# A change to a kernel

A Trainium2 kernel in raw Bass. Each change is traced through the code before it is run; then its result is given, and at the end why.

## The inputs

From the reference program:

~~~python
kernel_name = 'mk_xattn_seq_d4_seqx_r8_bd66a8'
~~~

The reference program's inputs, by name, type and shape:

~~~text
x: float32 [2, 256, 256]
ctx_2048: float32 [2, 512, 256]
mask_BxS2_ik0: int32 [2, 512]
mask_BxS2_bf1: bool [2, 512]
L0_xattn_q_w: float32 [256, 256]
L0_xattn_q_b: float32 [256]
L0_xattn_kv_w: float32 [256, 512]
L0_xattn_kv_b: float32 [512]
L0_xattn_out_w: float32 [256, 256]
L0_xattn_out_b: float32 [256]
L0_xattn_postnorm_w: float32 [256]
L0_xattn_mlp_w1: float32 [256, 1024]
L0_xattn_mlp_b1: float32 [1024]
L0_xattn_mlp_w2: float32 [1024, 256]
L0_xattn_mlp_b2: float32 [256]
L1_xattn_ln1_scale: float32 [256]
L1_xattn_ln1_offset: float32 [256]
L1_xattn_wq1: float32 [256, 2048]
L1_xattn_bq1: float32 [2048]
L1_xattn_wk1: float32 [256, 2048]
L1_xattn_bk1: float32 [2048]
L1_xattn_wv1: float32 [256, 2048]
L1_xattn_bv1: float32 [2048]
L1_xattn_wo1: float32 [2048, 256]
L1_xattn_bo1: float32 [256]
L1_xattn_bias_k1: float32 [1, 1, 16, 128]
L1_xattn_bias_v1: float32 [1, 1, 16, 128]
L1_xattn_ln2_scale: float32 [256]
L1_xattn_ln2_offset: float32 [256]
L1_xattn_wq2: float32 [256, 2048]
L1_xattn_bq2: float32 [2048]
L1_xattn_wk2: float32 [256, 2048]
L1_xattn_bk2: float32 [2048]
L1_xattn_wv2: float32 [256, 2048]
L1_xattn_bv2: float32 [2048]
L1_xattn_wo2: float32 [2048, 256]
L1_xattn_bo2: float32 [256]
L1_xattn_bias_k2: float32 [1, 1, 16, 128]
L1_xattn_bias_v2: float32 [1, 1, 16, 128]
L1_xattn_ln_mlp_scale: float32 [256]
L1_xattn_ln_mlp_offset: float32 [256]
L1_xattn_w_fc1: float32 [256, 1024]
L1_xattn_b_fc1: float32 [1024]
L1_xattn_w_fc2: float32 [1024, 256]
L1_xattn_b_fc2: float32 [256]
L2_xattn_Wq: float32 [256, 256]
L2_xattn_Wk: float32 [256, 256]
L2_xattn_Wv: float32 [256, 256]
L2_xattn_Wo: float32 [256, 256]
L2_xattn_ln_gamma: float32 [256]
L2_xattn_ln_beta: float32 [256]
L2_xattn_gate: float32 [1]
L3_xattn_ln1_w: float32 [256]
L3_xattn_ln1_b: float32 [256]
L3_xattn_q_w: float32 [256, 256]
L3_xattn_q_b: float32 [256]
L3_xattn_k_w: float32 [256, 256]
L3_xattn_k_b: float32 [256]
L3_xattn_v_w: float32 [256, 256]
L3_xattn_v_b: float32 [256]
L3_xattn_cproj_w: float32 [256, 256]
L3_xattn_cproj_b: float32 [256]
L3_xattn_ln2_w: float32 [256]
L3_xattn_ln2_b: float32 [256]
L3_xattn_fc_w: float32 [256, 1024]
L3_xattn_fc_b: float32 [1024]
L3_xattn_proj_w: float32 [1024, 256]
L3_xattn_proj_b: float32 [256]
~~~

## The kernel

This version passes the check below. Parts that the changes do not touch are left out, as marked.

~~~python
from contextlib import ExitStack
import numpy as np
from concourse import mybir
F32 = mybir.dt.float32
F32R = mybir.dt.float32r
I32 = mybir.dt.int32
U8 = mybir.dt.uint8
ALU = mybir.AluOpType
ACT = mybir.ActivationFunctionType
AX = mybir.AxisListType
P = 128
B = 2
Q = 256
S = 512
D = 256
KT = D // P
ROWS = B * Q
RT = ROWS // P
CT = B * S // P
H = 16
DN = D // H
# ... lines 22 to 24 left out
PAIRS = H // 2
# ... lines 26 to 28 left out
def raw(ap):
    return ap.bitcast(F32)
class Ring:
    def __init__(self, banks, sem, name):
        self.banks = banks
        self.n = len(banks)
        self.full = sem(f"{name}_full")
        self.hi_done = sem(f"{name}_hi_done")
        self.free = [sem(f"{name}_free{i}") for i in range(self.n)]
    def bank(self, job):
        return self.banks[job % self.n]
    def wait_bank(self, pe, job):
        if job >= self.n:
            pe.wait_ge(self.free[job % self.n], job // self.n)
    def wait_evacuated(self, engine, job):
        engine.wait_ge(self.free[job % self.n], job // self.n + 1)
    def freed_by(self, job):
        return self.free[job % self.n]
# ... lines 47 to 57 left out
        self.engine, self.done, self.count = engine, done, 0
# ... lines 59 to 62 left out
def row_statistics(nc, link, rows, tiles, stats, moments, shifted, eps, centred):
    for t in range(tiles):
        last = nc.vector.bn_stats(stats[:, t, :], rows[:, t, :])
# ... lines 66 to 68 left out
        last = nc.vector.bn_aggr(moments[:, t, :], stats[:, t, :])
        if t == tiles - 1:
            link(last)
    if not centred:
        link(nc.vector.tensor_tensor(shifted[:, 0:tiles], moments[:, 0:tiles, 0], moments[:, 0:tiles, 0], ALU.mult))
        link(nc.vector.tensor_tensor(shifted[:, 0:tiles], shifted[:, 0:tiles], moments[:, 0:tiles, 1], ALU.add))
        return nc.vector.tensor_scalar(shifted[:, 0:tiles], shifted[:, 0:tiles], eps, None, ALU.add)
    return nc.vector.tensor_scalar(shifted[:, 0:tiles], moments[:, 0:tiles, 1], eps, None, ALU.add)
class Phase:
# ... lines 78 to 93 left out
    def sem(self, name):
        self.sems.append(self.nc.alloc_semaphore(f"{self.name}_{name}"))
        return self.sems[-1]
    def ring(self, banks):
        return Ring(banks, self.sem, "ring")
    def block(self):
        return self.ctx.enter_context(self.nc.Block())
def transpose_context(nc, io, keep):
    with Phase(nc, "prep") as ph:
        ctx_rows = ph.sb("ctx_rows", [P, CT, D])
        ring = ph.ring(ph.psum(4))
        loaded, cleared, ident_ready = ph.sem("loaded"), ph.sem("cleared"), ph.sem("ident_ready")
# ... lines 106 to 129 left out
        def _(act):
            for job, (to, _, kt, t0) in enumerate(jobs):
                act.wait_ge(ring.full, job + 1)
                nc.scalar.copy(to[0][:, kt, t0 * P:t0 * P + 512], ring.bank(job)[:, :]).then_inc(ring.hi_done, 1)
        @block.vector
        def _(dve):
            for job, (to, _, kt, t0) in enumerate(jobs):
                dve.wait_ge(ring.hi_done, job + 1)
                nc.vector.tensor_tensor(to[1][:, kt, t0 * P:t0 * P + 512], ring.bank(job)[:, :],
                                        raw(to[0][:, kt, t0 * P:t0 * P + 512]), ALU.subtract).then_inc(ring.freed_by(job), 1)
def narrow_attention(nc, io, keep, cfg):
    name, nk, queries, sources = cfg["name"], cfg["nk"], cfg["queries"], cfg["keys"]
    nkt = nk // P
    extra = nk - S
    quads = H // 4
    units = B * quads
    OCTETS = B * KT
    with Phase(nc, name) as ph:
        w_qkv = ph.sb("w_qkv", [P, 2, 3, 512], F32R)
        w_out = ph.sb("w_out", [P, 2, 2, 512], F32R)
        bias = ph.sb("bias", [P, 8])
        out_bias = ph.sb("out_bias", [P, D])
        gate = ph.sb("gate", [P, 1])
        q_parts = ph.sb("q_parts", [P, 2, KT, ROWS], F32R)
        qT = [q_parts[:, part, :, :] for part in range(2)]
        kT_at = nc.sbuf_base
        assert kT_at % 32 == 0
        kT = ph.hilo("kT", [P, KT, B * nk])
        v = ph.sb("v", [P, B * nkt, H * 32])
        k_stack = [ph.sb("k_stack", [P, 4, nk], F32R),
                   w_qkv[:, :, :, :].rearrange("p s i n -> p (s i n)")[:, 0:4 * nk].rearrange("p (t n) -> p t n", t=4)]
        q_stack = [ph.sb(f"q_stack{i}", [P, 2, 4, Q], F32R) for i in range(2)]
# ... lines 162 to 168 stand in the diff
        if cfg["bias_values"]:
            wide_parts = [nc.alloc_sbuf_tensor_at(f"{name}_wide_wo{i}", [P, heads, D], F32, offset=at)
                          for i, (heads, at) in enumerate(((2 * KT * B * nk // D, kT_at), (2 * KT * ROWS // D, keep["latT_at"])))]
            wide_at = [(i, h) for i, part in enumerate(wide_parts) for h in range(part.shape[1])]
            def wide_wo(at):
                return wide_parts[wide_at[at][0]][:, wide_at[at][1], :]
            wide_cols = ph.sb("wide_cols", [P, 2, 4, H])
            spread = ph.sb("spread", [P, 2, H, 32])
            wide_loaded, cols_loaded, spread_clear, spread_ready = ph.sem("wide_loaded"), ph.sem("cols_loaded"), ph.sem("spread_clear"), ph.sem("spread_ready")
        mask_raw = flat[0:1, 5 * 512:5 * 512 + B * S].bitcast(cfg["mask_dtype"])[:, 0:B * S]
        neg_max, row_sum, inverse = (ph.sb(n, [P, small_slots]) for n in ("neg_max", "row_sum", "inverse"))
        attended = [ph.sb("attended_hi", [P, quads, ROWS], F32R), q_parts[:, :, :, :].rearrange("p s k n -> p (s k) n")]
        mask_row = attended[0][0:1, :, :].rearrange("o k n -> o (k n)")[:, 0:B * nk].rearrange("o (b n) -> o b n", b=B)
        slot_width = -(-nk // 512) * 512
# ... lines 183 to 189 stand in the diff
        mask_dram = nc.dram_tensor(f"{name}_mask_dram", [1, B, nk], F32).ap()
        written = [ph.sem(f"written{o}") for o in range(OCTETS)]
        loaded, small_loaded = [ph.sem(f"loaded{i}") for i in range(5)], ph.sem("small_loaded")
        bias_loaded, mask_loaded, mask_written = ph.sem("bias_loaded"), ph.sem("mask_loaded"), ph.sem("mask_written")
        w_hi, w_lo = ph.sem("w_hi"), ph.sem("w_lo")
        zeroed, padding_set, mask_ready, gate_ready = ph.sem("zeroed"), ph.sem("padding_set"), ph.sem("mask_ready"), ph.sem("gate_ready")
        cleared = [ph.sem(f"cleared{i}") for i in range(2)]
        stack_loaded = [ph.sem(f"stack_loaded{i}") for i in range(2)]
        scores_full, max_done, exp_done = ph.sem("scores_full"), ph.sem("max_done"), ph.sem("exp_done")
        inverse_done, normed, dve_done, bias_ready = ph.sem("inverse_done"), ph.sem("normed"), ph.sem("dve_done"), ph.sem("bias_ready")
# ... lines 200 to 204 left out
        key_jobs = {(mt, b): [("k", mt, b, c0, n) for c0, n in ([(0, S)] + ([(S, extra)] if extra else []))]
                    for mt in range(KT) for b in range(B)}
        front = ["rows"] * (KT if cfg["rows"] else 0) + key_jobs[0, 0] + [("q", 0)] + key_jobs[1, 0] + [("q", 1)] + \
                key_jobs[0, 1] + key_jobs[1, 1]
        parts = NormParts(ph, cfg["lnp"]) if cfg["rows"] else None
        v_jobs = [(b, 2 * i) for b in range(B) for i in range(nkt // 2)]
        v0 = len(front)
        u0 = v0 + len(v_jobs)
        tj = 2 * nkt // 4
        HEADS = units * 4
        def key_source(part, kt, b, c0, n):
            src, per = (sources[0], S) if c0 < S else (sources[1], extra)
# ... lines 217 to 233 stand in the diff
        o0 = u0 + len(order)
        by_act = lambda g, c: c % 2 == 0
        unit_copies = lambda unit: [job_of["T", 4 * unit + j, c] for j in range(4) for c in range(tj)]
        @block.sync
        def _(sp):
            for i in WEIGHTS:
                sp.dma_start(stage[:, i, :], io[cfg["w"]][:, i, :]).then_inc(loaded[i], 16)
                if i == WEIGHTS[0]:
                    sp.dma_start(bias[:, :], io[cfg["bias"]]).then_inc(bias_loaded, 16)
# ... lines 243 to 249 left out
            if cfg["bias_values"]:
                for i in range(2):
                    sp.dma_start(wide_cols[:, i, :, :], io[f"L1_cols{i + 1}"]).then_inc(cols_loaded, 16)
            def write(o):
                b, kt = divmod(o, KT)
                ring.wait_evacuated(sp, front.index(key_jobs[kt, b][-1]))
                for c, part in enumerate(K_PARTS):
                    heads = k_dram[o, :, :, c, :].rearrange("h r n -> (h r) n")
                    sp.dma_start(heads, raw(kT[part][:, kt, b * nk:(b + 1) * nk])).then_inc(written[o], 16)
                if o == 0:
                    sp.wait_ge(mask_ready, 1)
                    sp.dma_start(mask_dram, raw(mask_row[:, :, :])).then_inc(mask_written, 16)
                ring.wait_evacuated(sp, front.index(("q", kt)))
                for c, part in enumerate(Q_PARTS):
                    heads = q_dram[o, :, :, c, :].rearrange("h r n -> (h r) n")
                    sp.dma_start(heads, raw(qT[part][:, kt, b * Q:(b + 1) * Q])).then_inc(written[o], 16)
            for o in range(OCTETS):
# ... lines 267 to 277 left out
                for a in range(2):
                    row = 64 * a + 48
                    sp.dma_start(raw(k_stack[r][row:row + 1, :, :]),
                                 mask_dram[0:1, b:b + 1, :].broadcast_to([1, 4, nk])).then_inc(stack_loaded[r], 16)
                sp.wait_ge(written[o], 96)
                for a in range(2):
                    rows = slice(64 * a, 64 * a + 48)
                    sp.dma_start(raw(k_stack[r][rows, :, :]), k_dram[o, a:8:2, :, :, :].rearrange("t r c n -> (r c) t n")).then_inc(stack_loaded[r], 16)
                    sp.dma_start(raw(q_stack[r][rows, a, :, :]), q_dram[o, a:8:2, :, :, :].rearrange("t r c n -> (r c) t n")).then_inc(stack_loaded[r], 16)
                if o == 1 and cfg["bias_values"]:
# ... lines 288 to 291 left out
                    for part, to in enumerate(wide_parts):
                        n0 = wide_at.index((part, 0))
                        for i in range(2):
                            h0, h1 = max(n0 - i * H, 0), min(n0 + to.shape[1] - i * H, H)
                            if h0 < h1:
                                sp.dma_start(to[:, h0 + i * H - n0:h1 + i * H - n0, :], rows[i][:, h0:h1, :]).then_inc(wide_loaded, 16)
        stack_dmas = 6
        @block.gpsimd
        def _(pool):
# ... lines 301 to 303 left out
            if extra:
                nc.gpsimd.memset(raw(mask_row[:, :, S:nk]), 0.0).then_inc(padding_set, 1)
            pool.wait_ge(mask_ready, 1)
            for r in range(2):
                if r:
                    padding = v[:, :, :].rearrange("p t (h d) -> p t h d", d=32)[:, :, :, DN:32]
                    nc.gpsimd.memset(padding, 0.0).then_inc(padding_set, 1)
                    if cfg["bias_values"]:
                        nc.gpsimd.memset(spread[:, :, :, :], 0.0).then_inc(spread_clear, 1)
                nc.gpsimd.memset(raw(q_stack[r][:, :, :, :]), 0.0).then_inc(zeroed, 1)
                pool.wait_ge(zeroed, r + 1)
                for a in range(2):
                    nc.gpsimd.memset(raw(q_stack[r][64 * a + 32:64 * a + 64, a, :, :]), 1.0).then_inc(cleared[r], 1)
# ... lines 317 to 319 left out
                nc.gpsimd.memset(raw(k_stack[r][:, :, :]), 0.0).then_inc(cleared[r], 1)
# ... lines 321 to 326 left out
        def _(pe):
            for job, item in enumerate(front):
                if item == "rows":
                    if job == parts.first:
# ... lines 331 to 335 left out
                if kind == "q" and parts:
                    for back in range(KT):
                        ring.wait_evacuated(pe, parts.first + back)
# ... lines 339 to 345 left out
                last.then_inc(ring.full, 1)
            for i, (b, t0) in enumerate(v_jobs):
                job = v0 + i
                pe.wait_ge(w_lo, 3)
                ring.wait_bank(pe, job)
                for t in range(2):
                    for kt in range(KT):
                        last = product3(nc, ring.bank(job)[:, t * D:(t + 1) * D],
# ... lines 354 to 370 stand in the diff
                for c in range(tj):
                    job = job_of["T", g, c]
                    ring.wait_bank(pe, job)
                    for i in range(4):
                        qt, kt = divmod(4 * c + i, nkt)
# ... lines 376 to 395 stand in the diff
                    octet, e = divmod(g, 8)
                    r = octet % 2
                    if e == 0:
                        pe.wait_ge(stack_loaded[r], 16 * stack_dmas * (octet // 2 + 1))
                    for qt in range(2):
                        m = 2 * g + qt
                        if m >= score_slots:
                            pe.wait_ge(exp_done, m - score_slots + 1)
                        for c0, n in [(0, S)] + ([(S, extra)] if extra else []):
                            last = nc.tensor.matmul(slot_scores(m)[:, c0:c0 + n], q_stack[r][:, e % 2, e // 2, qt * P:(qt + 1) * P],
# ... lines 406 to 428 stand in the diff
        def projected(item):
            if item[0] == "q":
                return [t[:, item[1], :] for t in qT], ROWS, item[1]
            kind, mt, b, c0, n = item
            return [t[:, mt, b * nk + c0:b * nk + c0 + n] for t in kT], n, 2 + mt
        @block.scalar
        def _(act):
            load_table(nc, keep, ACT.Exp)
# ... lines 437 to 444 left out
            for job, item in enumerate(front):
# ... lines 446 to 449 left out
                nc.scalar.activation(out[0], ring.bank(job)[:, 0:n], ACT.Identity,
                                     bias=bias[:, column:column + 1]).then_inc(ring.hi_done, 1)
            for i in WEIGHTS[3:]:
                act.wait_ge(loaded[i], 16)
                nc.scalar.copy(w[0][i], stage[:, i, :]).then_inc(w_hi, 1)
            act.wait_ge(small_loaded, 32)
            if cfg["gated"]:
                nc.scalar.activation(gate[:, :], gate[:, :], ACT.Tanh).then_inc(gate_ready, 1)
            act.wait_ge(padding_set, 2 if extra else 1)
            for i, (b, t0) in enumerate(v_jobs):
                job = v0 + i
                act.wait_ge(ring.full, job + 1)
                for t in range(2):
                    last = nc.scalar.copy(v[:, b * nkt + t0 + t, :].rearrange("p (h d) -> p h d", h=H)[:, :, 0:DN],
# ... lines 464 to 490 stand in the diff
                        small = m % small_slots
                        act.wait_ge(max_done, m + 1)
                        if m >= probs_slots:
                            act.wait_ge(ring.full, job_of["T", (m - probs_slots) // 2, tj - 1] + 1)
                        nc.scalar.activation(probs[:, m % probs_slots, :], slot_scores(m), ACT.Exp,
                                             bias=neg_max[:, small:small + 1],
                                             accum_out=row_sum[:, small:small + 1]).then_inc(exp_done, 1)
                if g >= LAG:
                    evacuate(g - LAG)
            high_v(units - 1)
        @block.vector
        def _(dve):
            link = Chain(dve, dve_done)
            if parts:
                norm_link = Chain(dve, parts.dve_done)
                parts.normalise(nc, dve, norm_link, keep["x"], 1e-5, True)
                if parts.plain:
                    parts.split(nc, dve, norm_link, ring, queries)
            for n, i in enumerate(WEIGHTS[:3]):
                dve.wait_ge(w_hi, n + 1)
                nc.vector.scalar_tensor_tensor(w[1][i], stage[:, i, :], 1.0 if i else cfg["scale"], raw(w[0][i]),
                                               ALU.mult, ALU.subtract).then_inc(w_lo, 1)
                if n == 0:
                    dve.wait_ge(bias_loaded, 16)
                    nc.vector.tensor_scalar(bias[:, 0:2], bias[:, 0:2], cfg["scale"], None, ALU.mult).then_inc(bias_ready, 1)
# ... lines 516 to 518 left out
                    nc.vector.tensor_scalar(mask_row[0:1, :, 0:S], mask_raw[0:1, :].rearrange("o (b s) -> o b s", b=B), 0.0, MASKED,
# ... lines 520 to 523 left out
            def low(job, nth, out, col, n):
                dve.wait_ge(ring.hi_done, nth + 1)
                nc.vector.scalar_tensor_tensor(out[1], ring.bank(job)[:, 0:n], bias[:, col:col + 1], raw(out[0]),
                                               ALU.add, ALU.subtract).then_inc(ring.freed_by(job), 1)
            for job, item in enumerate(front):
# ... lines 529 to 531 left out
                low(job, job, out, column, n)
            for n, i in enumerate(WEIGHTS[3:], 3):
                dve.wait_ge(w_hi, n + 1)
                nc.vector.tensor_tensor(w[1][i], stage[:, i, :], raw(w[0][i]), ALU.subtract).then_inc(w_lo, 1)
            if cfg["bias_values"]:
                dve.wait_ge(cols_loaded, 32)
                dve.wait_ge(spread_clear, 1)
                for i in range(2):
                    for c in range(4):
                        last = nc.vector.tensor_tensor(spread[:, i, c:H:4, c], wide_cols[:, i, 3, c:H:4],
                                                       wide_cols[:, i, 2, c:H:4], ALU.subtract)
                last.then_inc(spread_ready, 1)
            def low_v(unit):
                if unit == 0:
# ... lines 546 to 552 stand in the diff
                    for m in (2 * g, 2 * g + 1):
                        small = m % small_slots
                        dve.wait_ge(scores_full, m + 1)
                        nc.vector.tensor_reduce(neg_max[:, small:small + 1], slot_scores(m), AX.X, ALU.max,
                                                negate=True).then_inc(max_done, 1)
                if 1 <= g <= HEADS:
                    dve.wait_ge(exp_done, 2 * g)
                    small = (2 * g - 2) % small_slots
                    if 2 * g - 2 >= small_slots:
                        dve.wait_ge(normed, 2 * g - small_slots)
                    sums = row_sum[:, small:small + 2]
                    if cfg["nan_if_masked"] and (g - 1) % H == 0:
                        link(nc.vector.tensor_scalar(spoiled[:, :], neg_max[:, small:small + 2], -MASKED, 0.0, ALU.mult, ALU.mult))
                        link(nc.vector.tensor_tensor(spoiled[:, :], spoiled[:, :], sums, ALU.add))
# ... lines 567 to 580 stand in the diff
            for t in range(RT):
                last = nc.vector.tensor_tensor(keep["x"][:, t, :] if cfg["in_place"] else keep["sum"][:, t, :],
                                               keep["x"][:, t, :], out_bias[:, :], ALU.add)
            link(last)
            low_v(units - 1)
            for t in range(RT):
                job = o0 + t
                rows = (keep["x"] if cfg["in_place"] else keep["sum"])[:, t, :]
                dve.wait_ge(ring.full, job + 1)
                nc.vector.scalar_tensor_tensor(rows, ring.bank(job)[:, 0:D], gate[:, 0:1] if cfg["gated"] else 1.0, rows,
                                               ALU.mult, ALU.add).then_inc(ring.freed_by(job), 1)
class NormParts:
    def __init__(self, ph, lnp, tiles=RT, first=0, tag="", place=None):
        sb = place or ph.sb
        self.lnp, self.tiles, self.first = lnp, tiles, first
        self.jobs = [(kt, 4 * g) for kt in range(KT) for g in range(tiles // 4)]
        self.plain = lnp is None
        if self.plain:
            self.whole = sb(tag + "whole", [P, KT, tiles * P])
            self.dve_done = ph.sem(tag + "norm_step")
            return
        self.normed = sb(tag + "normed", [P, tiles, D])
# ... lines 603 to 606 left out
        self.cols_loaded, self.power_set = ph.sem(tag + "cols_loaded"), ph.sem(tag + "power_set")
        self.shifted_ready, self.rstd_ready, self.normed_ready = ph.sem(tag + "shifted_ready"), ph.sem(tag + "rstd_ready"), ph.sem(tag + "normed_ready")
        self.dve_done = ph.sem(tag + "norm_step")
# ... lines 610 to 625 left out
    def apply(self, nc, dve, rows, centred):
# ... lines 627 to 629 left out
        for t in range(self.tiles):
            mean = self.moments[:, t, 0:1] if centred else 0.0
            last = nc.vector.tensor_scalar(self.normed[:, t, :], rows[:, t, :], mean, self.rstd[:, t:t + 1],
                                           ALU.subtract, ALU.mult)
# ... lines 634 to 637 left out
    def transpose(self, nc, pe, ring, keep):
# ... lines 639 to 641 left out
        for job, (kt, t0) in enumerate(self.jobs, self.first):
# ... lines 643 to 647 left out
    def scale(self, nc, act, ring):
        if not self.plain:
            act.wait_ge(self.cols_loaded, 16)
        for job, (kt, t0) in enumerate(self.jobs, self.first):
            act.wait_ge(ring.full, job + 1)
            if self.plain:
                nc.scalar.copy(self.whole[:, kt, t0 * P:t0 * P + 512], ring.bank(job)[:, :]).then_inc(ring.hi_done, 1)
                continue
            nc.scalar.activation(self.whole[:, kt, t0 * P:t0 * P + 512], ring.bank(job)[:, :], ACT.Identity,
                                 bias=self.scale_shift[:, 2 + kt:3 + kt],
                                 scale=self.scale_shift[:, kt:kt + 1]).then_inc(ring.hi_done, 1)
    def split(self, nc, dve, link, ring, out):
        for job, (kt, t0) in enumerate(self.jobs, self.first):
            hi, lo, whole = (t[:, kt, t0 * P:t0 * P + 512] for t in (*out, self.whole))
            dve.wait_ge(ring.hi_done, job + 1)
            link(nc.vector.tensor_copy(hi, whole))
            nc.vector.tensor_tensor(lo, whole, raw(hi), ALU.subtract).then_inc(ring.freed_by(job), 1)
def mlp(nc, io, keep, cfg):
    with Phase(nc, cfg["name"]) as ph:
# ... lines 667 to 670 left out
        b2 = ph.sb("b2", [P, D])
# ... lines 672 to 675 left out
        if cfg["context"]:
            context = NormParts(ph, cfg["context_lnp"], CT, first=KT + FT, tag="context_")
            context_rows, context_loaded = ph.sb("context_rows", [P, CT, D]), ph.sem("context_loaded")
        ring = ph.ring(ph.psum(4))
        loaded = [ph.sem(f"loaded{i}") for i in range(4)]
        small_loaded, w_hi, w_lo = ph.sem("small_loaded"), ph.sem("w_hi"), ph.sem("w_lo")
# ... lines 682 to 693 left out
        def _(sp):
# ... lines 695 to 705 left out
            if cfg["out"] is not None:
# ... lines 707 to 711 left out
        def _(pool):
            if fold:
                nc.gpsimd.memset(fold.spread[:, :, :, :], 0.0).then_inc(fold.clear, 1)
# ... lines 715 to 718 left out
        def _(pe):
# ... lines 720 to 737 left out
            for t in range(RT):
# ... lines 739 to 744 left out
                for f in range(FT):
                    if t == 0:
                        ring.wait_evacuated(pe, up0 + f)
                    last = product3(nc, ring.bank(job)[:, 0:D], [x[:, f, t * P:(t + 1) * P] for x in hidden],
# ... lines 749 to 751 left out
        def _(act):
            load_table(nc, keep, cfg["gelu"])
            for i in range(8):
                act.wait_ge(loaded[i // 2], 16)
                nc.scalar.copy(w[0][:, i, :], stage[:, i, :]).then_inc(w_hi, 1)
# ... lines 757 to 759 left out
            for m in range(FT):
# ... lines 761 to 764 left out
                nc.scalar.activation(activated[:, m % 4, :], ring.bank(job)[:, :], cfg["gelu"],
                                     bias=b1[:, m:m + 1]).then_inc(ring.hi_done, 1)
            if cfg["context"]:
                context.scale(nc, act, ring)
            if fold:
                act.wait_ge(ring.full, fold_job + 1)
                nc.scalar.copy(fold.rows[:, :], ring.bank(fold_job)[:, :]).then_inc(ring.freed_by(fold_job), 1)
                act.wait_ge(ring.full, turn_job + 1)
                nc.scalar.copy(keep["folded"][:, :, :, :].rearrange("p i k (j c) -> p (i k) j c", c=4),
                               ring.bank(turn_job)[:, :].rearrange("p (x j r) -> p x j r", x=2 * KT, r=32)[:, :, :, 0:4]
                               ).then_inc(ring.freed_by(turn_job), 1)
        @block.vector
        def _(dve):
            link = Chain(dve, parts.dve_done)
            parts.normalise(nc, dve, link, rows, cfg["eps"], cfg["centred"])
            for i in range(8):
                dve.wait_ge(w_hi, i + 1)
                nc.vector.tensor_tensor(w[1][:, i, :], stage[:, i, :], raw(w[0][:, i, :]), ALU.subtract).then_inc(w_lo, 1)
# ... lines 783 to 785 left out
            for t in range(RT):
                last = nc.vector.tensor_tensor(keep["x"][:, t, :], keep["x"][:, t, :], b2[:, :], ALU.add)
            link(last)
            for m in range(FT):
                job = up0 + m
                dve.wait_ge(ring.hi_done, up0 + m + 1)
                link(nc.vector.tensor_copy(hidden[0][:, m, :], activated[:, m % 4, :]))
                nc.vector.tensor_tensor(hidden[1][:, m, :], activated[:, m % 4, :], raw(hidden[0][:, m, :]),
                                        ALU.subtract).then_inc(ring.freed_by(job), 1)
# ... lines 795 to 804 left out
            for t in range(RT):
                job = down_job(t)
                dve.wait_ge(ring.full, job + 1)
                nc.vector.tensor_tensor(keep["x"][:, t, :], ring.bank(job)[:, 0:D], keep["x"][:, t, :],
                                        ALU.add).then_inc(ring.freed_by(job), 1)
class BiasKeyFold:
    def __init__(self, ph):
        self.wq = [ph.sb(f"fold_wq{i}", [P, H, D]) for i in range(2)]
        self.cols = [ph.sb(f"fold_cols{i}", [P, 4, H]) for i in range(2)]
        self.spread = ph.sb("fold_spread", [P, 2, H, 32])
        self.rows = ph.sb("fold_rows", [P, 2 * D])
        self.loaded = [ph.sem(f"fold_loaded{i}") for i in range(2)]
        self.cols_loaded, self.clear, self.ready = ph.sem("fold_cols_loaded"), ph.sem("fold_clear"), ph.sem("fold_ready")
# ... lines 818 to 823 left out
    def spread_keys(self, nc, dve):
        dve.wait_ge(self.cols_loaded, 32)
        dve.wait_ge(self.clear, 1)
        for i in range(2):
            for c in range(4):
                last = nc.vector.tensor_copy(self.spread[:, i, c:H:4, c], self.cols[i][:, 1, c:H:4])
        last.then_inc(self.ready, 1)
    def multiply(self, nc, pe, bank):
        pe.wait_ge(self.ready, 1)
        for i in range(2):
            pe.wait_ge(self.loaded[i], 16)
            for c in range(4):
                for j in range(4):
                    h = 4 * j + c
                    last = nc.tensor.matmul(bank[32 * j:32 * j + 32, i * D:(i + 1) * D], self.spread[:, i, h, :],
# ... lines 839 to 844 left out
def wide_attentions(nc, io, keep, audT):
# ... lines 846 to 848 left out
    UN = 2 * B
    GL = PAIRS * UN
    SK = S // P
# ... lines 852 to 865 left out
    with Phase(nc, name) as ph:
        stage = [ph.sb(f"stage{j}", [P, 2048]) for j in range(2)]
        w = [ph.hilo(f"w{j}", [P, 1536]) for j in range(2)]
        wo = [ph.hilo(f"wo{j}", [P, 2, D]) for j in range(2)]
        q = [ph.hilo(f"q{j}", [P, 2, ROWS]) for j in range(2)]
        k = [audT, ph.hilo("k1", [P, 2, B * S])]
        v = [ph.hilo(f"v{j}", [P, CT, 2 * DW]) for j in range(2)]
        cols = [ph.sb(f"cols{i}", [P, 4, H]) for i in range(LAYERS)]
        bk = [ph.sb(f"bk{i}", [P, H]) for i in range(LAYERS)]
        out_bias = [ph.sb(f"out_bias{i}", [P, D]) for i in range(LAYERS)]
        bias_product = [ph.sb(f"bias_product{i}", [P, H]) for i in range(LAYERS)]
        probs = ph.sb("probs", [P, 2, 2, S])
        probsT = [ph.hilo(f"probsT{j}", [P, 2 * SK * P]) for j in range(2)]
        attended = [ph.hilo(f"attended{j}", [P, Q]) for j in range(2)]
# ... lines 880 to 893 left out
        job_of, n = {}, 0
# ... lines 895 to 897 left out
        for layer in range(LAYERS):
# ... lines 899 to 902 left out
            for gl in range(GL + 1):
                g = layer * GL + gl
                p, u = divmod(g, UN)
# ... lines 906 to 909 left out
                if gl < GL:
# ... lines 911 to 913 left out
                    if context_job(layer, gl) is not None:
                        job_of["context", context_job(layer, gl)] = n
                        n += 1
                if gl == GL:
                    job_of["bias", layer] = n
                    n += 1
                if gl:
                    job_of["V", g - 1] = n
# ... lines 922 to 924 left out
        parts = [NormParts(ph, f"L1_ln{i + 1}p", first=job_of["norm0", i], tag=f"of{i}_",
# ... lines 926 to 931 left out
        context_rows = [parts[1].normed[:, t, :] for t in range(4)] + \
                       [parts[1].whole[:, :, :].rearrange("p k n -> p (k n)")[:, t * D:(t + 1) * D] for t in range(4)]
        context_loaded, context_whole = ph.sem("context_loaded"), ph.sem("context_whole")
        ones = ph.sb("ones", [P, P])
        banks = ph.psum(4)
        scores = ph.ctx.enter_context(nc.psum_tensor(f"{name}_scores", [P, 2, S], F32))
        sums = ph.ctx.enter_context(nc.psum_tensor(f"{name}_sums", [P, RT, D], F32))
        ring = ph.ring(banks)
        loaded, small_loaded = [ph.sem(f"loaded{j}") for j in range(2)], ph.sem("small_loaded")
        pool_done, w_ready, wo_ready = ph.sem("pool_done"), ph.sem("w_ready"), ph.sem("wo_ready")
        cols_scaled, out_done, scores_full = ph.sem("cols_scaled"), ph.sem("out_done"), ph.sem("scores_full")
        max_done, exp_done, normed, dve_done = ph.sem("max_done"), ph.sem("exp_done"), ph.sem("normed"), ph.sem("dve_done")
        bias_scored = ph.sem("bias_scored")
        sums_full, sums_free = ph.sem("sums_full"), ph.sem("sums_free")
        first_loaded = [ph.sem(f"first_loaded{c}") for c in range(4)]
        first_hi, first_lo, ones_set = ph.sem("first_hi"), ph.sem("first_lo"), ph.sem("ones_set")
        block = ph.block()
        FIRST_ORDER = (1, 2, 0, 3)
        def unit(g):
            p, u = divmod(g, UN)
            return p % 2, u // B, u % B, 2 * (p % PAIRS) + u // B
        @block.sync
        def _(sp):
# ... lines 955 to 963 left out
            for p in range(1, ALL):
# ... lines 965 to 969 left out
                if p == PAIRS + 2:
# ... lines 971 to 974 left out
                    for half, to in enumerate((parts[1].normed[:, :, :], parts[1].whole[:, :, :].rearrange("p k (t n) -> p (k t) n", n=D))):
                        sp.dma_start(to, io["ctx_2048"].rearrange("b (t p) d -> p (b t) d", p=P)[:, 4 * half:4 * half + 4, :]).then_inc(context_loaded, 16)
        @block.gpsimd
        def _(pool):
# ... lines 979 to 983 left out
            for p in range(ALL):
# ... lines 985 to 987 left out
                if p:
# ... lines 989 to 993 left out
                    nc.gpsimd.tensor_tensor(w[j][1][:, :], stage[j][:, 0:1536], raw(w[j][0][:, :]),
                                            ALU.subtract).then_inc(w_ready, 1)
# ... lines 996 to 1004 left out
                nc.gpsimd.tensor_tensor(wo[j][1][:, :, :].rearrange("p h n -> p (h n)"), part,
                                        raw(wo[j][0][:, :, :]).rearrange("p h n -> p (h n)"), ALU.subtract).then_inc(wo_ready, 1)
        @block.tensor
        def _(pe):
            def project(p, item):
# ... lines 1010 to 1012 left out
                for t in range(2 if item[0] == "v" else 1):
                    for kt in range(KT):
# ... lines 1015 to 1017 left out
                        elif item[0] == "k":
                            out = ring.bank(job)[:, :]
                            lhs = both(wk, np.s_[:, kt, item[1] * DW:(item[1] + 1) * DW])
                            rhs = both(keep["ctxT"], np.s_[:, kt, item[2] * S:(item[2] + 1) * S])
# ... lines 1022 to 1036 left out
            def score(g):
                j, hh, b, h = unit(g)
                if g:
                    pe.wait_ge(exp_done, 3 * g - 1)
                for qt in range(2):
                    at = b * Q + qt * P
                    last = product3(nc, scores[:, qt, :], both(q[j], np.s_[:, hh, at:at + P]),
                                    both(k[j], np.s_[:, hh, b * S:(b + 1) * S]), True, True)
# ... lines 1045 to 1054 left out
            def product_v(g):
                j, hh, b, h = unit(g)
                job = job_of["V", g]
                if hh == 0:
                    for t in range(b * SK, (b + 1) * SK, 2):
                        ring.wait_evacuated(pe, job_of[g // UN, ("v", t)])
                ring.wait_evacuated(pe, job_of["T", g, 0])
                ring.wait_evacuated(pe, job_of["T", g, 1])
                ring.wait_bank(pe, job)
                for kt in range(SK):
                    weights = [t[:, :].rearrange("p (q k n) -> p q k n", q=2, k=SK)[:, :, kt, :] for t in probsT[g % 2]]
                    last = product3(nc, ring.bank(job)[:, 0:Q], both(v[j], np.s_[:, b * SK + kt, hh * DW:(hh + 1) * DW]),
                                    weights, kt == 0, kt == SK - 1)
                last.then_inc(ring.full, 1)
            def output(g):
                j, hh, b, h = unit(g)
                pe.wait_ge(wo_ready, g // UN + 1)
                ring.wait_evacuated(pe, job_of["V", g])
                if g % GL == 0 and g:
                    pe.wait_ge(sums_free, g // GL)
                for qt in range(2):
                    last = product3(nc, sums[:, b * 2 + qt, :], both(attended[g % 2], np.s_[:, qt * P:(qt + 1) * P]),
                                    both(wo[j], np.s_[:, hh, :]), h == 0 and qt == 0, False, loose=True)
                last.then_inc(out_done, 1)
            def bias_probabilities(layer):
                job = job_of["bias", layer]
# ... lines 1081 to 1084 left out
            def bias_products(layer):
                ring.wait_evacuated(pe, job_of["bias", layer])
                for t in range(RT):
                    last = nc.tensor.matmul(sums[:, t, :], bias_probsT[:, t * P:(t + 1) * P], keep["bias_values"][:, layer, :],
# ... lines 1089 to 1158 left out
        def _(act):
            load_table(nc, keep, ACT.Exp)
            def high(job, out, column, n=512):
                act.wait_ge(ring.full, job + 1)
                source = ring.bank(job)[:, 0:n]
                if column is None:
                    nc.scalar.copy(out, source).then_inc(ring.hi_done, 1)
                else:
                    nc.scalar.activation(out, source, ACT.Identity, bias=column).then_inc(ring.hi_done, 1)
# ... lines 1168 to 1174 left out
            for layer in range(LAYERS):
# ... lines 1176 to 1185 left out
                for what, by in (("bias_scores", scale), ("neg_bias_scores", -scale)):
                    last = nc.scalar.mul(keep[what][:, :, :].rearrange("p t h -> p (t h)"), ring.bank(job)[:, 0:RT * H], by)
                    last.then_inc(bias_scored if by > 0 else ring.freed_by(job), 1)
                high(job_of[p0, QS[1]], destination(p0, QS[1])[0], bias_of(p0, QS[1]))
                for gl in range(GL + 1):
# ... lines 1191 to 1195 left out
                    if gl < GL:
# ... lines 1197 to 1203 left out
                        if context_job(layer, gl) is not None:
# ... lines 1205 to 1211 left out
                            nc.scalar.activation(context.whole[part], ring.bank(job_of["context", i])[:, :], ACT.Identity,
                                                 bias=context.scale_shift[:, 2 + kt:3 + kt],
                                                 scale=context.scale_shift[:, kt:kt + 1]).then_inc(context_whole, 1)
                            act.wait_ge(context_whole, i + 1)
                            nc.scalar.copy(audT[0][part], context.whole[part]).then_inc(ring.hi_done, 1)
                    else:
                        job = job_of["bias", layer]
                        act.wait_ge(ring.full, job + 1)
                        nc.scalar.copy(bias_probsT[:, :], ring.bank(job)[:, :]).then_inc(ring.freed_by(job), 1)
# ... lines 1221 to 1224 left out
        def _(dve):
            link = Chain(dve, dve_done)
            highs = [0]
            def low(job, out, column, n=512):
                highs[0] += 1
                dve.wait_ge(ring.hi_done, highs[0])
                source = ring.bank(job)[:, 0:n]
                if column is None:
                    nc.vector.tensor_tensor(out[1], source, raw(out[0]), ALU.subtract).then_inc(ring.freed_by(job), 1)
                else:
                    nc.vector.scalar_tensor_tensor(out[1], source, column, raw(out[0]), ALU.add,
                                                   ALU.subtract).then_inc(ring.freed_by(job), 1)
            def low_weights(n, c):
                dve.wait_ge(first_hi, n)
                part = np.s_[:, c * 512:(c + 1) * 512]
                nc.vector.scalar_tensor_tensor(w[0][1][part], stage[0][part], 1.0 if c else scale, raw(w[0][0][part]),
                                               ALU.mult, ALU.subtract).then_inc(first_lo, 1)
            def split_norm(layer):
                norm = parts[layer]
                for job, (kt, t0) in enumerate(norm.jobs, norm.first):
                    highs[0] += 1
                    hi, lo, whole = (t[:, kt, t0 * P:t0 * P + 512] for t in (*keep["hT"], norm.whole))
                    dve.wait_ge(ring.hi_done, highs[0])
                    link(nc.vector.tensor_copy(hi, whole))
                    nc.vector.tensor_tensor(lo, whole, raw(hi), ALU.subtract).then_inc(ring.freed_by(job), 1)
            def context_step(gl):
# ... lines 1251 to 1256 left out
                if gl == CONTEXT_MOMENTS:
# ... lines 1258 to 1260 left out
                    nc.vector.tensor_scalar(context.shifted[:, :], context.moments[:, :, 1], 1e-5, None,
                                            ALU.add).then_inc(context.shifted_ready, 1)
# ... lines 1263 to 1269 left out
            for layer in range(LAYERS):
# ... lines 1271 to 1305 left out
                for gl in range(GL + 1):
# ... lines 1307 to 1309 left out
                    if gl < GL:
# ... lines 1311 to 1315 left out
                        nc.vector.tensor_tensor(bias_shifted[:, s, :], keep["bias_scores"][:, 2 * b:2 * b + 2, h], neg_max[:, s, :],
                                                ALU.add).then_inc(max_done, 1)
# ... lines 1318 to 1320 left out
                    if gl < GL:
# ... lines 1322 to 1330 left out
                        if context_job(layer, gl) is not None:
# ... lines 1332 to 1335 left out
                            dve.wait_ge(ring.hi_done, highs[0])
                            nc.vector.tensor_tensor(audT[1][part], context.whole[part], raw(audT[0][part]),
                                                    ALU.subtract).then_inc(ring.freed_by(job_of["context", i]), 1)
# ... lines 1339 to 1355 left out
        keep = {"x": sb("x_rows", [P, RT, D]), "sum": sb("sum_rows", [P, RT, D]), "ident": sb("ident", [P, P]), "nowhere": sb("nowhere", [P, 1]),
                "bias_scores": sb("bias_scores", [P, RT, H]), "neg_bias_scores": sb("neg_bias_scores", [P, RT, H]),
                "bias_values": sb("bias_values", [P, 2, D]), "folded": sb("folded", [P, 2, KT, H])}
# ... lines 1359 to 1367 left out
        mlp(nc, io, keep, dict(name="L0m", rows="sum", lnp="L0_lnp", eps=1e-6, centred=False, w="L0_wm", b1="L0_b1", b2="L0_b2",
                               gelu=ACT.Gelu_apprx_tanh, out=None, fold=True, context=None))
# ... lines 1370 to 1380 left out
        mlp(nc, io, keep, dict(name="L3m", rows="x", lnp="L3_ln2p", eps=1e-5, centred=True, w="L3_wm", b1="L3_b1", b2="L3_b2",
                               gelu=ACT.Gelu_apprx_tanh, out="out", fold=False, context=None))
# ... lines 1383 to 1441 left out
~~~

## The check

Each version is built for the chip and then run in the instruction-level simulator with its race detector on. The run must end, and the outputs must be finite and agree with the reference within bounds. A version can fail by a data race, a semaphore race, a deadlock, NaN or inf, wrong values, a read of memory that it has not written, or a refusal by the build. The simulator fills memory that was never written with NaN and refuses most reads of bytes that still belong to an earlier tile.

## Change 1, to the kernel above

~~~diff
--- before.py
+++ after.py
@@ -162,7 +162,8 @@
         score_slots, probs_slots, small_slots = (4, 8, 8) if nk == S else (2, 6, 8)
         probs = ph.sb("probs", [P, probs_slots, nk])
         spoiled = ph.sb("spoiled", [P, 2])
-        TSLOTS = 5
+        PIECES = 3 if nk == S else 2
+        TSLOTS = 4 + PIECES
         probsT = ph.sb("probsT", [P, TSLOTS, 2 * nkt * P])
         flat = probsT[:, :, :].rearrange("p s n -> p (s n)")
         stage = flat[:, 0:5 * 512].rearrange("p (i n) -> p i n", i=5)
@@ -183,7 +184,9 @@
         score_banks = score_slots * slot_width // 512
         banks = ph.psum(8 - score_banks)
         scores = ph.ctx.enter_context(nc.psum_tensor(f"{name}_scores", [P, score_slots, slot_width], F32))
+        values_bank = banks.pop()
         ring = ph.ring(banks)
+        values_full, values_high, values_done = ph.sem("values_full"), ph.sem("values_high"), ph.sem("values_done")
         q_dram = nc.dram_tensor(f"{name}_q_dram", [OCTETS, 8, DN, 3, Q], F32).ap()
         k_dram = nc.dram_tensor(f"{name}_k_dram", [OCTETS, 8, DN, 3, nk], F32).ap()
         Q_PARTS, K_PARTS = (0, 1, 0), (0, 0, 1)
@@ -217,17 +220,18 @@
             at = b * per + (c0 if c0 < S else c0 - S)
             return src[part][:, kt, at:at + n]
         LAG = 3 if nk == S else 2
-        def product_before(t):
-            return t // 4 - 1 if t % 4 == 1 and t >= 4 else None
-        BIAS_UNIT = 2
+        def piece_beside(t):
+            return divmod(t - 5, 4) if t >= 5 and (t - 5) % 4 < PIECES else None
+        def last_piece(t):
+            return piece_beside(t) is not None and piece_beside(t)[1] == PIECES - 1
+        def bias_beside(t):
+            return t - 14 if cfg["bias_values"] and t in (14, 15) else None
+        values = values_bank[:, 0:Q]
         order = []
         for t in range(HEADS):
-            if product_before(t) is not None:
-                order.append(("V", product_before(t), 0))
-                if cfg["bias_values"] and product_before(t) == BIAS_UNIT:
-                    order.append(("B", 0, 0))
             order += [("T", t, c) for c in range(tj)]
-        order.append(("V", units - 1, 0))
+            if bias_beside(t) is not None:
+                order.append(("B", bias_beside(t), 0))
         def slot_scores(m):
             return scores[:, m % score_slots, 0:nk]
         job_of = {what: u0 + i for i, what in enumerate(order)}
@@ -354,17 +358,16 @@
                                         [key_source(part, kt, b, (t0 + t) * P, P) for part in range(2)],
                                         [t_[:, kt, :] for t_ in wv], kt == 0, kt == KT - 1)
                 last.then_inc(ring.full, 1)
-            def values_of_bias():
-                job = job_of["B", 0, 0]
+            def values_of_bias(i):
+                job = job_of["B", i, 0]
                 pe.wait_ge(spread_ready, 1)
                 pe.wait_ge(wide_loaded, 16 * 3)
                 ring.wait_bank(pe, job)
-                for i in range(2):
-                    for c in range(4):
-                        for j in range(4):
-                            h = 4 * j + c
-                            last = nc.tensor.matmul(ring.bank(job)[32 * j:32 * j + 32, i * D:(i + 1) * D], spread[:, i, h, :],
-                                                    wide_wo(i * H + h), start=c == 0, stop=c == 3)
+                for c in range(4):
+                    for j in range(4):
+                        h = 4 * j + c
+                        last = nc.tensor.matmul(ring.bank(job)[32 * j:32 * j + 32, 0:D], spread[:, i, h, :],
+                                                wide_wo(i * H + h), start=c == 0, stop=c == 3)
                 last.then_inc(ring.full, 1)
             def transpose_head(g):
                 pe.wait_ge(normed, 2 * g + 2)
@@ -376,20 +379,22 @@
                         last = nc.tensor.transpose(ring.bank(job)[:, i * P:(i + 1) * P],
                                                    probs[:, (2 * g + qt) % probs_slots, kt * P:(kt + 1) * P], keep["ident"][:, :])
                     last.then_inc(ring.full, 1)
-            def product_v(unit):
-                job = job_of["V", unit, 0]
-                ring.wait_bank(pe, job)
+            def product_v(unit, first=0, end=PIECES):
                 b, quad = divmod(unit, quads)
-                for back in range(ring.n):
-                    ring.wait_evacuated(pe, unit_copies(unit)[-1 - back])
-                for kt in range(nkt):
+                if first == 0:
+                    if unit:
+                        pe.wait_ge(values_done, unit)
+                    for back in range(ring.n):
+                        ring.wait_evacuated(pe, unit_copies(unit)[-1 - back])
+                for kt in range(first * nkt // PIECES, end * nkt // PIECES):
                     for j in range(4):
                         g = 4 * unit + j
                         moving = probsT[:, g % TSLOTS, :].rearrange("p (t k n) -> p t k n", t=2, k=nkt)[:, :, kt, :]
-                        last = nc.tensor.matmul(ring.bank(job)[32 * j:32 * j + 32, 0:Q],
+                        last = nc.tensor.matmul(values[32 * j:32 * j + 32, :],
                                                 v[:, b * nkt + kt, 32 * (4 * quad + j):32 * (4 * quad + j) + 32],
                                                 moving, start=kt == 0, stop=kt == nkt - 1)
-                last.then_inc(ring.full, 1)
+                if end == PIECES:
+                    last.then_inc(values_full, 1)
             for g in range(HEADS + LAG):
                 t = g - LAG
                 if g < HEADS:
@@ -406,23 +411,24 @@
                                                     k_stack[r][:, e // 2, c0:c0 + n], start=True, stop=True)
                         last.then_inc(scores_full, 1)
                 if t >= 0:
-                    if product_before(t) is not None:
-                        product_v(product_before(t))
-                        if cfg["bias_values"] and product_before(t) == BIAS_UNIT:
-                            values_of_bias()
+                    if piece_beside(t) is not None:
+                        unit, piece = piece_beside(t)
+                        product_v(unit, piece, piece + 1)
                     transpose_head(t)
+                    if bias_beside(t) is not None:
+                        values_of_bias(bias_beside(t))
             product_v(units - 1)
             pe.wait_ge(w_lo, 5)
             for t in range(RT):
                 job, own = o0 + t, quads * (t // 2 + 1) - 1
                 if t == 0:
-                    ring.wait_evacuated(pe, job_of["V", own, 0])
+                    pe.wait_ge(values_done, own + 1)
                 if t == 2:
-                    ring.wait_evacuated(pe, job_of["V", own - 1, 0])
+                    pe.wait_ge(values_done, own)
                 ring.wait_bank(pe, job)
                 for quad in range(quads):
                     if t == 2 and quad == quads - 1:
-                        ring.wait_evacuated(pe, job_of["V", own, 0])
+                        pe.wait_ge(values_done, own + 1)
                     last = product3(nc, ring.bank(job)[:, 0:D], [x[:, quad, t * P:(t + 1) * P] for x in attended],
                                     [x[:, quad, :] for x in wo], quad == 0, quad == quads - 1)
                 last.then_inc(ring.full, 1)
@@ -464,27 +470,25 @@
                                           ring.bank(job)[:, t * D:(t + 1) * D].rearrange("p (h d) -> p h d", h=H))
                 last.then_inc(ring.freed_by(job), 1)
             def evacuate(t):
-                if product_before(t) is not None:
-                    high_v(product_before(t))
-                    if cfg["bias_values"] and product_before(t) == BIAS_UNIT:
-                        job = job_of["B", 0, 0]
-                        act.wait_ge(ring.full, job + 1)
-                        nc.scalar.copy(keep["bias_values"][:, :, :].rearrange("h i n -> h (i n)"),
-                                       ring.bank(job)[:, :]).then_inc(ring.freed_by(job), 1)
                 for c in range(tj):
                     if by_act(t, c):
                         job = job_of["T", t, c]
                         act.wait_ge(ring.full, job + 1)
                         nc.scalar.copy(probsT[:, t % TSLOTS, c * 512:(c + 1) * 512],
                                        ring.bank(job)[:, :]).then_inc(ring.freed_by(job), 1)
+                if last_piece(t):
+                    high_v(piece_beside(t)[0])
+                if bias_beside(t) is not None:
+                    job = job_of["B", bias_beside(t), 0]
+                    act.wait_ge(ring.full, job + 1)
+                    nc.scalar.copy(keep["bias_values"][:, bias_beside(t), :], ring.bank(job)[:, 0:D]).then_inc(ring.freed_by(job), 1)
             def high_v(unit):
                 if unit == 0:
                     act.wait_ge(mask_written, 16)
-                job = job_of["V", unit, 0]
                 b, quad = divmod(unit, quads)
-                act.wait_ge(ring.full, job + 1)
-                nc.scalar.activation(attended[0][:, quad, b * Q:(b + 1) * Q], ring.bank(job)[:, 0:Q], ACT.Identity,
-                                     bias=bias[:, 4 + quad:5 + quad]).then_inc(ring.hi_done, 1)
+                act.wait_ge(values_full, unit + 1)
+                nc.scalar.activation(attended[0][:, quad, b * Q:(b + 1) * Q], values, ACT.Identity,
+                                     bias=bias[:, 4 + quad:5 + quad]).then_inc(values_high, 1)
             for g in range(HEADS + LAG):
                 if g < HEADS:
                     for m in (2 * g, 2 * g + 1):
@@ -546,7 +550,10 @@
                     for o in range(OCTETS):
                         dve.wait_ge(written[o], 96)
                 b, quad = divmod(unit, quads)
-                low(job_of["V", unit, 0], v0 + unit, [t[:, quad, b * Q:(b + 1) * Q] for t in attended], 4 + quad, Q)
+                dve.wait_ge(values_high, unit + 1)
+                hi, lo = (t[:, quad, b * Q:(b + 1) * Q] for t in attended)
+                nc.vector.scalar_tensor_tensor(lo, values, bias[:, 4 + quad:5 + quad], raw(hi),
+                                               ALU.add, ALU.subtract).then_inc(values_done, 1)
             for g in range(HEADS + LAG):
                 t = g - LAG
                 if g < HEADS:
@@ -567,14 +574,14 @@
                         sums = spoiled[:, :]
                     nc.vector.reciprocal(inverse[:, small:small + 2], sums).then_inc(inverse_done, 1)
                 if t >= 0:
-                    if product_before(t) is not None:
-                        low_v(product_before(t))
                     for c in range(tj):
                         if not by_act(t, c):
                             job = job_of["T", t, c]
                             dve.wait_ge(ring.full, job + 1)
                             nc.vector.tensor_copy(probsT[:, t % TSLOTS, c * 512:(c + 1) * 512],
                                                   ring.bank(job)[:, :]).then_inc(ring.freed_by(job), 1)
+                    if last_piece(t):
+                        low_v(piece_beside(t)[0])
             dve.wait_ge(small_loaded, 32)
             if cfg["gated"]:
                 dve.wait_ge(gate_ready, 1)
~~~

### Trace

1. The diff, hunk by hunk.
 - Sizes: `PIECES` is 3 or 2 and `TSLOTS` goes from 5 to 7 (nk 512) or 6 (other nk), growing `probsT`.
 - PSUM: `values_bank = banks.pop()` leaves a shorter ring. Three semaphores appear: `values_full`, `values_high`, `values_done`.
 - Schedule: `piece_beside`, `last_piece` and `bias_beside` replace `product_before`. `order` loses the V jobs and has two B jobs instead of one.
 - PE: `values_of_bias(i)` does one half. `product_v` runs in kt pieces into `values`. The final loop waits on `values_done`.
 - ACT: `evacuate` copies T first, then runs `high_v`, then the bias half.
 - DVE: `low_v` uses the new semaphores and runs after the T copies.

2. Shapes. `v_jobs` uses `nkt // 2`. The bias overlay gives heads 2*2*2*nk/256 + 8, which reaches 32 at nk 768, so there nkt = 6 and tj = 3. At nk 512, nkt = 4 and tj = 2. Score banks are 4*512/512 = 4, or 2*1024/512 = 4. Either way `ph.psum(4)` yields four banks, the pop leaves three for the ring, and all 8 banks are used as before.

3. Piece ranges. For nkt 4 and three pieces, kt runs 0..1, 1..2, 2..4. For nkt 6 and two pieces, 0..3 and 3..6. All kt are covered once, with `start` at kt 0 and `stop` at the last. Unit u, piece p sits at t = 5 + 4u + p. At t = 31 with three pieces, 26 divides into unit 6, piece 2; with two pieces unit 6 ends at t = 30. Unit 7 is done whole by `product_v(units - 1)`. No unit is missing or repeated.

4. Does an open accumulation in `values` survive the interleaved transposes? The Trainium skill's PSUM page says `first_mm` clears bits over the whole bank for the quadrants it writes. The transposes and bias matmuls go to ring banks, and each j owns one 32-partition quadrant of `values`. No other start lands there, so the partial sums hold.

5. Are probsT slots overwritten before the last piece? At nk 512, unit 0 uses slots 0..3 and heads 4, 5, 6 use slots 4, 5, 6. Head 7 takes slot 0. Piece 2 is issued at t = 7 before `transpose_head(7)`, and the evacuation waits `ring.full` from that transpose. The TensorE page states matmuls complete in program order, so the reads are over. At nk 768, head 6 takes slot 0 of 6 and piece 1 is issued at t = 6 first. The same order closes it, and a middle unit shifts both by 4.

6. Are all copies of a unit present before piece 0? The wait covers the last three T jobs. With tj 3, these are three consecutive jobs of one head, one per bank. With tj 2, they are c1 and c0 of the last head and c1 of the one before, consecutive since B jobs exist only at nk 768. Each `free` count implies all earlier jobs of that bank, including the v jobs. Pieces 1 and 2 follow in PE order.

7. Do ring counts still work with three banks? `wait_bank` needs `free[job % 3] >= job // 3`, and every job is freed once: front by DVE, v by ACT, T by ACT or DVE, B by ACT, output by DVE. A bank may now alternate between ACT and DVE. The second increment follows a PE job that waited for the first, so the increments are ordered and no wait is ambiguous. PE issue order is T t then B, matching `order`, so `ring.full` counts agree. `hi_done` is no longer used after the front jobs, and `low_v` now counts `values_high` by unit.

8. The values handshake. PE increments `values_full` on the last matmul; ACT waits unit + 1, reads, and increments `values_high`; DVE waits unit + 1, reads both `values` and `hi`, and increments `values_done`; PE waits `values_done >= unit` before the next piece 0. ACT, DVE and PE never share the bank at once.

9. Can this cycle? At nk 512, PE at g = 12 (t = 9) needs `values_done` 1. That comes from ACT and DVE at g = 10, after T7. ACT's exps there need T6 full, issued by PE at g = 9, and scores of g = 10, issued before t = 7. T t c1 needs T(t-1) c0, evacuated in ACT iteration g - 1, whose exps need only scores g - 1. At nk 768, LAG 2: T t needs the three T(t-1) copies, done at iteration g - 1; scores m = 2g need exp 2g - 2 from ACT iteration g - 1, which itself needs T(g-4). All are earlier on PE, so no cycle appears.

10. Bias jobs. T14, B0, T15, B1 use ring banks in turn. B0 waits its bank, `spread_ready` and `wide_loaded` 48; the three loads match the overlay of 24 + 8 heads. Its output is `[0:D]`, four quadrants, each started at c = 0. ACT copies it into `keep["bias_values"][:, i, :]`, shape [P, 256], after T14 and T15. Both halves are written. T16 needs T15's copies, issued before B1's copy, so nothing blocks.

11. Waits of removed blocks. The final loop had waits on V jobs 3, 6 and 7; now `values_done` 4, 7 and 8 replace them exactly. `high_v(0)` keeps `mask_written`, and `low_v(0)` keeps the four `written` waits, only later.

12. Space at nk 768. Phase bytes per partition: 12288 + 8192 + 1088 + 8192 + 24576 + 24576 + 12288 + 16384 + 18432 + 36864 + 4608 + 8192 + about 128, which is 175808. Kept: x and sum 8192, ident 512, nowhere 32, scores 512, bias_values 2048, folded 256, ctxT 16384, latT 8192, together 36128. The sum is 211936 against about 208 KiB from the SBUF page: about 1 KiB spare. If this phase also held `NormParts` storage, at least 4096 more would overflow. Whether `rows` is set there, and other kept tensors, stand in left-out lines. The printed total fits narrowly. At nk 512 it is far smaller.

13. Operands. `values` slices are an AP of a PSUM bank, read once by each instruction; the scalar_tensor_tensor has one PSUM tensor input. GpSimd never touches it. Legal.

14. Weighing. Every hazard traced closes; the riskiest new access is the evacuation of head 4u + 7 into slot 4u, closed by the transpose's `ring.full` being issued after the last piece. The remaining doubt is the thin SBUF margin. The forecast is a pass.

Verdict before the run: it passes the check (chance of passing: 77 in 100).

### Result

The version passed the check.

## Why change 1 passed

A near version failed with a data race:

~~~text
PsumBankConflict: PSUM bank conflict (core 0): Activation READ(L2a_bank3) and the earlier PE WRITE(L2a_bank3) both use PSUM bank 3, partitions 0-31, and nothing orders them: the earlier instruction is PE instruction #4951 and engine Activation is only synchronized with PE instructions through #4944.
Prior Instruction I-11140 :  PE Matmult wait:S[L2a_ring_free1]>=9 out=[dt.float32@L2a_bank3_set+256:[[512, 32], [1, 256]]] in=[dt.float32@L2a_probsT_set+4096:[[8192, 128], [512, 2], [1, 128]], dt.float32@L2a_v_set+128:[[4096, 128], [1, 32]]] start_tensor_calc=True stop_tensor_calc=False tile_size=(128, 32) tile_position=(0, 0) 
[cut]
~~~

From that version to this one (the hunks that bear on the fault; 3 others are left out):

~~~diff
--- before.py
+++ after.py
@@ -225,9 +225,7 @@
         def last_piece(t):
             return piece_beside(t) is not None and piece_beside(t)[1] == PIECES - 1
-        LAST_IN_LOOP = PIECES < 4
         def bias_beside(t):
             return t - 14 if cfg["bias_values"] and t in (14, 15) else None
-        def values(unit):
-            return values_bank[:, (unit % 2) * Q:(unit % 2 + 1) * Q]
+        values = values_bank[:, 0:Q]
         order = []
         for t in range(HEADS):
@@ -385,6 +383,6 @@
                 b, quad = divmod(unit, quads)
                 if first == 0:
-                    if unit >= 2:
-                        pe.wait_ge(values_done, unit - 1)
+                    if unit:
+                        pe.wait_ge(values_done, unit)
                     for back in range(ring.n):
                         ring.wait_evacuated(pe, unit_copies(unit)[-1 - back])
@@ -393,5 +391,5 @@
                         g = 4 * unit + j
                         moving = probsT[:, g % TSLOTS, :].rearrange("p (t k n) -> p t k n", t=2, k=nkt)[:, :, kt, :]
-                        last = nc.tensor.matmul(values(unit)[32 * j:32 * j + 32, :],
+                        last = nc.tensor.matmul(values[32 * j:32 * j + 32, :],
                                                 v[:, b * nkt + kt, 32 * (4 * quad + j):32 * (4 * quad + j) + 32],
                                                 moving, start=kt == 0, stop=kt == nkt - 1)
@@ -420,6 +418,4 @@
                     if bias_beside(t) is not None:
                         values_of_bias(bias_beside(t))
-            if not LAST_IN_LOOP:
-                product_v(units - 2, PIECES - 1, PIECES)
             product_v(units - 1)
             pe.wait_ge(w_lo, 5)
@@ -492,5 +488,5 @@
                 b, quad = divmod(unit, quads)
                 act.wait_ge(values_full, unit + 1)
-                nc.scalar.activation(attended[0][:, quad, b * Q:(b + 1) * Q], values(unit), ACT.Identity,
+                nc.scalar.activation(attended[0][:, quad, b * Q:(b + 1) * Q], values, ACT.Identity,
                                      bias=bias[:, 4 + quad:5 + quad]).then_inc(values_high, 1)
             for g in range(HEADS + LAG):
@@ -559,5 +553,5 @@
                 dve.wait_ge(values_high, unit + 1)
                 hi, lo = (t[:, quad, b * Q:(b + 1) * Q] for t in attended)
-                nc.vector.scalar_tensor_tensor(lo, values(unit), bias[:, 4 + quad:5 + quad], raw(hi),
+                nc.vector.scalar_tensor_tensor(lo, values, bias[:, 4 + quad:5 + quad], raw(hi),
                                                ALU.add, ALU.subtract).then_inc(values_done, 1)
             for g in range(HEADS + LAG):
~~~

The place most easily broken is the single accumulation region `values = values_bank[:, 0:Q]`, which PE reuses for every unit while ACT and then DVE read it. The line that keeps it right is `pe.wait_ge(values_done, unit)` under `if unit:`. PE cannot start unit u until DVE has finished `low_v(u - 1)`. DVE waits for `values_high`, and ACT raises that after waiting for `values_full`. So the three engines take the bank in turn.

The near version split the bank into two column halves by `unit % 2` and waited only `pe.wait_ge(values_done, unit - 1)` from unit 2 on. PE could then write one half while ACT still read the other. The message shows this: a PE matmul at `L2a_bank3_set+256`, the odd half, with `start_tensor_calc=True`, against an Activation read of the same bank, partitions 0-31, which is `high_v(0)`: the write's operands, `L2a_v_set+128` and slot 4 of `probsT`, are those of unit 1, for which this version had no wait on `values_done`. The deciding rule is in the message and in the Trainium skill's PSUM page: engines conflict by bank and 32-partition quadrant, so disjoint columns do not separate them. On the chip the page gives `PSUM_COLLISION` and wrong data; that was not run here.

The trace in hindsight. The forecast was right. Step 8 decided it, by walking `values_full`, `values_high` and `values_done` around one bank.

Step 9 is false in "whose exps need only scores g - 1": once `m >= probs_slots` they also wait `ring.full` for T(t-2), which PE issues earlier, so no cycle follows. Step 10 is incomplete in "T16 needs T15's copies": with three banks, the job three back from T16 c2 is B1, so T16 c2 also waits for B1's copy. ACT makes that copy in `evacuate(15)`, one iteration before T16, so nothing blocks there either.

Step 12 rested on left-out lines for kept tensors and `rows`; the pass settles that space suffices. The pass also settles the cycle question of step 9 for this build.

To carry over. When an accumulator's PSUM bank is shared across units and engines, check that the writer waits for the last reader of the whole bank and quadrant, since splitting the bank by columns does not make accesses independent.
